# Edge and node loops written out in full, with the edge gathers and scatters indexed straight from the full index tables

A Trainium2 kernel in raw Bass, reviewed for correctness before it was run.

## The reference

~~~python
import numpy as np
import jax
import jax.numpy as jnp
def _softmax(x, axis=-1):
    return jax.nn.softmax(x, axis=axis)
def _gelu(x):
    return jax.nn.gelu(x, approximate=True)
def _silu(x):
    return jax.nn.silu(x)
def _sigmoid(x):
    return jax.nn.sigmoid(x)
def _layernorm(x, axis=-1, eps=1e-05):
    m = jnp.mean(x, axis=axis, keepdims=True)
    v = jnp.var(x, axis=axis, keepdims=True)
    return (x - m) / jnp.sqrt(v + eps)
def _scatter_add(tgt, idx, src, axis=0):
    return tgt.at[idx].add(src)
def _segment_sum(src, seg, n):
    return jax.ops.segment_sum(src, seg, n)
kernel_name = 'mk_gnn_resnorm_d4_gnn_r64_34cb14'
def setup_inputs(seed: int=0):
    np.random.seed(seed)
    _w = jnp.asarray
    def _rec_inputs():
        import jax
        import jax.numpy as jnp
        _gk = jax.random.key(seed)
        x = -0.0003713 + 1 * jax.random.normal(jax.random.fold_in(_gk, 1), (100000, 128), jnp.float32)
        src = jax.random.randint(jax.random.fold_in(_gk, 2), (50000,), 0, 100000, jnp.int32)
        dst = jnp.minimum((100000 * jax.random.uniform(jax.random.fold_in(_gk, 3), (50000,)) ** 2.0).astype(jnp.int32), 99999)
        _o = jnp.argsort(dst, stable=True)
        src = src[_o]
        dst = dst[_o]
        edge_attr_64 = 0.000167468 + 1.0002 * jax.random.normal(jax.random.fold_in(_gk, 12), (50000, 64), jnp.float32)
        edge_type_64 = jax.random.randint(jax.random.fold_in(_gk, 14), (50000,), 0, 64, jnp.int32)
        edge_weight1 = jax.random.uniform(jax.random.fold_in(_gk, 15), (50000, 1), jnp.float32, 0.0, 0.999998)
        return (x, src, dst, edge_attr_64, edge_type_64, edge_weight1)
    x, src, dst, edge_attr_64, edge_type_64, edge_weight1 = _rec_inputs()
    def _L0_gnn_setup():
        import jax, jax.numpy as jnp
        import numpy as np
        N_NODES = 100000
        N_EDGES = 10000
        HID = 128
        EDGE_D = 64
        GLOB_D = 64
        LN_EPS = 1e-05
        def _linear(x, W, b):
            return x @ W.T + b
        key = jax.random.key(seed)
        ks = jax.random.split(key, 16)
        s = lambda d: 1.0 / np.sqrt(d)
        inp = {'node_state': jax.random.normal(ks[0], (N_NODES, HID), jnp.float32), 'edge_index': jax.random.randint(ks[1], (2, N_EDGES), 0, N_NODES, jnp.int64), 'edge_state': jax.random.normal(ks[2], (N_EDGES, EDGE_D), jnp.float32), 'global_state': jax.random.normal(ks[3], (GLOB_D,), jnp.float32), 'Wm1': jax.random.uniform(ks[4], (HID, HID + EDGE_D + GLOB_D), jnp.float32, -s(HID + EDGE_D + GLOB_D), s(HID + EDGE_D + GLOB_D)), 'bm1': jnp.zeros((HID,), jnp.float32), 'Wm2': jax.random.uniform(ks[5], (HID, HID), jnp.float32, -s(HID), s(HID)), 'bm2': jnp.zeros((HID,), jnp.float32), 'Wu1': jax.random.uniform(ks[6], (HID, HID + HID + GLOB_D), jnp.float32, -s(HID + HID + GLOB_D), s(HID + HID + GLOB_D)), 'bu1': jnp.zeros((HID,), jnp.float32), 'Wu2': jax.random.uniform(ks[7], (HID, HID), jnp.float32, -s(HID), s(HID)), 'bu2': jnp.zeros((HID,), jnp.float32), 'ln_g': jnp.ones((HID,), jnp.float32), 'ln_b': jnp.zeros((HID,), jnp.float32)}
        return inp
    _L0_gnn_all = _L0_gnn_setup()
    _L0_gnn_in = {k: v for k, v in _L0_gnn_all.items() if k in ('global_state', 'Wm1', 'bm1', 'Wm2', 'bm2', 'Wu1', 'bu1', 'Wu2', 'bu2', 'ln_g', 'ln_b')}
    del _L0_gnn_all
    def _L1_gnn_setup():
        import jax, jax.numpy as jnp
        import numpy as np
        N_NODES = 50000
        N_EDGES = 12500
        NIN = 128
        NOUT = 128
        NHEAD = 4
        HEAD_DIM = NOUT // NHEAD
        NEG_SLOPE = 0.2
        key = jax.random.key(seed)
        k1, k2, k3, k4, k5 = jax.random.split(key, 5)
        x = jax.random.normal(k1, (N_NODES, NIN), dtype=jnp.float32)
        edge_index = jax.random.randint(k2, (2, N_EDGES), 0, N_NODES, dtype=jnp.int64)
        W = jax.random.normal(k3, (NIN, NOUT), dtype=jnp.float32) / np.sqrt(NIN)
        att_src = jax.random.normal(k4, (NHEAD, HEAD_DIM), dtype=jnp.float32) / np.sqrt(HEAD_DIM)
        att_dst = jax.random.normal(k5, (NHEAD, HEAD_DIM), dtype=jnp.float32) / np.sqrt(HEAD_DIM)
        bias = jnp.zeros((NOUT,), dtype=jnp.float32)
        return {'x': x, 'edge_index': edge_index, 'W': W, 'att_src': att_src, 'att_dst': att_dst, 'bias': bias}
    _L1_gnn_all = _L1_gnn_setup()
    _L1_gnn_in = {k: v for k, v in _L1_gnn_all.items() if k in ('W', 'att_src', 'att_dst', 'bias')}
    del _L1_gnn_all
    def _L2_gnn_setup():
        import jax, jax.numpy as jnp
        import numpy as np
        N_NODES = 50000
        N_EDGES = 12500
        IN_DIM = 128
        OUT_DIM = 128
        NUM_RELS = 64
        NUM_BASES = 4
        key = jax.random.key(seed)
        ks = jax.random.split(key, 8)
        feat = jax.random.normal(ks[0], (N_NODES, IN_DIM), dtype=jnp.float32)
        src = jax.random.randint(ks[1], (N_EDGES,), 0, N_NODES)
        dst = jax.random.randint(ks[2], (N_EDGES,), 0, N_NODES)
        etype = jax.random.randint(ks[3], (N_EDGES,), 0, NUM_RELS)
        norm = jax.random.uniform(ks[4], (N_EDGES, 1), dtype=jnp.float32)
        v_b = jax.random.normal(ks[5], (NUM_BASES, IN_DIM, OUT_DIM), dtype=jnp.float32) * (2.0 / np.sqrt(IN_DIM + OUT_DIM))
        a_rb = jax.random.normal(ks[6], (NUM_RELS, NUM_BASES), dtype=jnp.float32) * (2.0 / np.sqrt(NUM_RELS + NUM_BASES))
        loop_weight = jax.random.normal(ks[7], (IN_DIM, OUT_DIM), dtype=jnp.float32) * (2.0 / np.sqrt(IN_DIM + OUT_DIM))
        return {'feat': feat, 'src': src, 'dst': dst, 'etype': etype, 'norm': norm, 'v_b': v_b, 'a_rb': a_rb, 'loop_weight': loop_weight}
    _L2_gnn_all = _L2_gnn_setup()
    _L2_gnn_in = {k: v for k, v in _L2_gnn_all.items() if k in ('v_b', 'a_rb', 'loop_weight')}
    del _L2_gnn_all
    def _L3_gnn_setup():
        import jax, jax.numpy as jnp
        import numpy as np
        N, E, C = (50000, 9375, 128)
        def _spline_conv(x, src, dst, u, W, root, b):
            n = x.shape[0]
            h0 = x @ W[0]
            h1 = x @ W[1]
            msg = (1.0 - u) * h0[src] + u * h1[src]
            agg = jax.ops.segment_sum(msg, dst, num_segments=n)
            deg = jax.ops.segment_sum(jnp.ones((src.shape[0],), msg.dtype), dst, num_segments=n)
            agg = agg / jnp.maximum(deg, 1.0)[:, None]
            return agg + x @ root + b
        key = jax.random.key(seed)
        ks = jax.random.split(key, 9)
        s = 1.0 / np.sqrt(C)
        return {'x': jax.random.normal(ks[0], (N, C), jnp.float32), 'edge_index': jax.random.randint(ks[1], (2, E), 0, N, jnp.int32), 'edge_attr': jax.random.uniform(ks[2], (E, 1), jnp.float32), 'W1': jax.random.normal(ks[3], (2, C, C), jnp.float32) * s, 'root1': jax.random.normal(ks[4], (C, C), jnp.float32) * s, 'b1': jax.random.normal(ks[5], (C,), jnp.float32) * 0.01, 'W2': jax.random.normal(ks[6], (2, C, C), jnp.float32) * s, 'root2': jax.random.normal(ks[7], (C, C), jnp.float32) * s, 'b2': jax.random.normal(ks[8], (C,), jnp.float32) * 0.01}
    _L3_gnn_all = _L3_gnn_setup()
    _L3_gnn_in = {k: v for k, v in _L3_gnn_all.items() if k in ('W1', 'root1', 'b1', 'W2', 'root2', 'b2')}
    del _L3_gnn_all
    return {'x': x, 'src': src, 'dst': dst, 'edge_attr_64': edge_attr_64, 'edge_type_64': edge_type_64, 'edge_weight1': edge_weight1, 'L0_gnn_global_state': _L0_gnn_in['global_state'], 'L0_gnn_Wm1': _L0_gnn_in['Wm1'], 'L0_gnn_bm1': _L0_gnn_in['bm1'], 'L0_gnn_Wm2': _L0_gnn_in['Wm2'], 'L0_gnn_bm2': _L0_gnn_in['bm2'], 'L0_gnn_Wu1': _L0_gnn_in['Wu1'], 'L0_gnn_bu1': _L0_gnn_in['bu1'], 'L0_gnn_Wu2': _L0_gnn_in['Wu2'], 'L0_gnn_bu2': _L0_gnn_in['bu2'], 'L0_gnn_ln_g': _L0_gnn_in['ln_g'], 'L0_gnn_ln_b': _L0_gnn_in['ln_b'], 'L1_gnn_W': _L1_gnn_in['W'], 'L1_gnn_att_src': _L1_gnn_in['att_src'], 'L1_gnn_att_dst': _L1_gnn_in['att_dst'], 'L1_gnn_bias': _L1_gnn_in['bias'], 'L2_gnn_v_b': _L2_gnn_in['v_b'], 'L2_gnn_a_rb': _L2_gnn_in['a_rb'], 'L2_gnn_loop_weight': _L2_gnn_in['loop_weight'], 'L3_gnn_W1': _L3_gnn_in['W1'], 'L3_gnn_root1': _L3_gnn_in['root1'], 'L3_gnn_b1': _L3_gnn_in['b1'], 'L3_gnn_W2': _L3_gnn_in['W2'], 'L3_gnn_root2': _L3_gnn_in['root2'], 'L3_gnn_b2': _L3_gnn_in['b2']}
def reference(x, src, dst, edge_attr_64, edge_type_64, edge_weight1, L0_gnn_global_state, L0_gnn_Wm1, L0_gnn_bm1, L0_gnn_Wm2, L0_gnn_bm2, L0_gnn_Wu1, L0_gnn_bu1, L0_gnn_Wu2, L0_gnn_bu2, L0_gnn_ln_g, L0_gnn_ln_b, L1_gnn_W, L1_gnn_att_src, L1_gnn_att_dst, L1_gnn_bias, L2_gnn_v_b, L2_gnn_a_rb, L2_gnn_loop_weight, L3_gnn_W1, L3_gnn_root1, L3_gnn_b1, L3_gnn_W2, L3_gnn_root2, L3_gnn_b2):
    import jax
    import jax.numpy as jnp
    def _L0_gnn_ref(node_state, edge_index, edge_state, global_state, Wm1, bm1, Wm2, bm2, Wu1, bu1, Wu2, bu2, ln_g, ln_b):
        import jax, jax.numpy as jnp
        import numpy as np
        N_NODES = 100000
        N_EDGES = 10000
        HID = 128
        EDGE_D = 64
        GLOB_D = 64
        LN_EPS = 1e-05
        def _linear(x, W, b):
            return x @ W.T + b
        src, dst = (edge_index[0], edge_index[1])
        num_nodes = node_state.shape[0]
        num_edges = edge_state.shape[0]
        g_edges = jnp.broadcast_to(global_state[None, :], (num_edges, GLOB_D))
        msg_in = jnp.concatenate([node_state[src], edge_state, g_edges], axis=-1)
        messages = _linear(jax.nn.relu(_linear(msg_in, Wm1, bm1)), Wm2, bm2)
        aggregated = jax.ops.segment_sum(messages, dst, num_segments=num_nodes)
        degree = jax.ops.segment_sum(jnp.ones((num_edges,), node_state.dtype), dst, num_segments=num_nodes)
        aggregated = aggregated / jnp.maximum(degree, 1.0)[:, None]
        g_nodes = jnp.broadcast_to(global_state[None, :], (num_nodes, GLOB_D))
        upd_in = jnp.concatenate([node_state, aggregated, g_nodes], axis=-1)
        delta = _linear(jax.nn.relu(_linear(upd_in, Wu1, bu1)), Wu2, bu2)
        h = node_state + delta
        mu = jnp.mean(h, axis=-1, keepdims=True)
        var = jnp.mean(jnp.square(h - mu), axis=-1, keepdims=True)
        return (h - mu) * jax.lax.rsqrt(var + LN_EPS) * ln_g + ln_b
    def _L1_gnn_ref(x, edge_index, W, att_src, att_dst, bias):
        import jax, jax.numpy as jnp
        import numpy as np
        N_NODES = 50000
        N_EDGES = 12500
        NIN = 128
        NOUT = 128
        NHEAD = 4
        HEAD_DIM = NOUT // NHEAD
        NEG_SLOPE = 0.2
        N = x.shape[0]
        xp = (x @ W).reshape(N, NHEAD, HEAD_DIM)
        a_src = jnp.einsum('nhc,hc->nh', xp, att_src)
        a_dst = jnp.einsum('nhc,hc->nh', xp, att_dst)
        loops = jnp.arange(N, dtype=edge_index.dtype)
        src = jnp.concatenate([edge_index[0], loops])
        dst = jnp.concatenate([edge_index[1], loops])
        e = jax.nn.leaky_relu(a_src[src] + a_dst[dst], NEG_SLOPE)
        m = jax.ops.segment_max(e, dst, num_segments=N)
        e = jnp.exp(e - m[dst])
        s = jax.ops.segment_sum(e, dst, num_segments=N)
        alpha = e / s[dst]
        msg = alpha[:, :, None] * xp[src]
        out = jax.ops.segment_sum(msg, dst, num_segments=N)
        return out.reshape(N, NOUT) + bias
    def _L2_gnn_ref(feat, src, dst, etype, norm, v_b, a_rb, loop_weight):
        import jax, jax.numpy as jnp
        import numpy as np
        N_NODES = 50000
        N_EDGES = 12500
        IN_DIM = 128
        OUT_DIM = 128
        NUM_RELS = 64
        NUM_BASES = 4
        num_nodes = feat.shape[0]
        num_bases = v_b.shape[0]
        h_b = jnp.einsum('ni,bio->nbo', feat, v_b)
        coef = a_rb[etype]
        msg = coef[:, 0:1] * h_b[src, 0]
        for b in range(1, num_bases):
            msg = msg + coef[:, b:b + 1] * h_b[src, b]
        msg = msg * norm
        agg = jax.ops.segment_sum(msg, dst, num_segments=num_nodes)
        h = agg + feat @ loop_weight
        return jax.nn.relu(h)
    def _L3_gnn_ref(x, edge_index, edge_attr, W1, root1, b1, W2, root2, b2):
        import jax, jax.numpy as jnp
        import numpy as np
        N, E, C = (50000, 9375, 128)
        def _spline_conv(x, src, dst, u, W, root, b):
            n = x.shape[0]
            h0 = x @ W[0]
            h1 = x @ W[1]
            msg = (1.0 - u) * h0[src] + u * h1[src]
            agg = jax.ops.segment_sum(msg, dst, num_segments=n)
            deg = jax.ops.segment_sum(jnp.ones((src.shape[0],), msg.dtype), dst, num_segments=n)
            agg = agg / jnp.maximum(deg, 1.0)[:, None]
            return agg + x @ root + b
        src, dst = (edge_index[0], edge_index[1])
        h = _spline_conv(x, src, dst, edge_attr, W1, root1, b1)
        return _spline_conv(h, src, dst, edge_attr, W2, root2, b2)
    edge_index = jnp.stack([src, dst])
    x = _layernorm(x + _L0_gnn_ref(x, edge_index, edge_attr_64, L0_gnn_global_state, L0_gnn_Wm1, L0_gnn_bm1, L0_gnn_Wm2, L0_gnn_bm2, L0_gnn_Wu1, L0_gnn_bu1, L0_gnn_Wu2, L0_gnn_bu2, L0_gnn_ln_g, L0_gnn_ln_b), axis=-1)
    x = _layernorm(x + _L1_gnn_ref(x, edge_index, L1_gnn_W, L1_gnn_att_src, L1_gnn_att_dst, L1_gnn_bias), axis=-1)
    x = _layernorm(x + _L2_gnn_ref(x, src, dst, edge_type_64, edge_weight1, L2_gnn_v_b, L2_gnn_a_rb, L2_gnn_loop_weight), axis=-1)
    x = _layernorm(x + _L3_gnn_ref(x, edge_index, edge_weight1, L3_gnn_W1, L3_gnn_root1, L3_gnn_b1, L3_gnn_W2, L3_gnn_root2, L3_gnn_b2), axis=-1)
    return x
_drawn_inputs = setup_inputs
def setup_inputs(seed=0):
    import zlib
    import numpy as np
    out = dict(_drawn_inputs(seed))
    spreads = {'L0_gnn_bm1': (0.0, 2.0),
     'L0_gnn_bm2': (0.0, 2.0),
     'L0_gnn_bu1': (0.0, 0.273),
     'L0_gnn_bu2': (0.0, 0.1),
     'L0_gnn_ln_g': (1.0, 0.2),
     'L0_gnn_ln_b': (0.0, 0.1),
     'L1_gnn_bias': (0.0, 0.1)}
    factors = {'edge_attr_64': 8.0,
     'L0_gnn_Wm1': 6.457,
     'L0_gnn_Wm2': 5.242,
     'L3_gnn_b1': 6.455,
     'L3_gnn_b2': 8.0}
    for name, (base, spread) in spreads.items():
        noise = np.random.default_rng([zlib.crc32(name.encode()), seed]).standard_normal(out[name].shape)
        drawn = base * np.exp(spread * noise) if base else spread * noise
        out[name] = jnp.asarray(drawn.astype(out[name].dtype))
    for name, factor in factors.items():
        out[name] = (out[name] * factor).astype(out[name].dtype)
    return out
~~~

## The kernel before

This version passed the check below.

Parts that the change does not touch are left out, as marked.

~~~python
from contextlib import ExitStack
import concourse.bass as bass
from concourse import mybir
F32 = mybir.dt.float32
BF16 = mybir.dt.bfloat16
I32 = mybir.dt.int32
ALU = mybir.AluOpType
ACT = mybir.ActivationFunctionType
AX = mybir.AxisListType
P = 128
C = 128
N = 100000
TILES = 392
RING = 7
ET = 2 * RING
ESTEPS = TILES // ET
ED = 64
RELS = 64
BASES = 4
HEADS = 4
HD = C // HEADS
RB = 8
BLOCK = P * RB
BLOCKS = -(-N // BLOCK)
G = C + HEADS
W = 136
HEAD = N
ROWS = -(-(N + P) // BLOCK) * BLOCK
AWAY = float(1 << 22)
PAD_DST = 1 << 21
LOW = 1.0e30
LN_EPS = 1e-5
FIELDS = 4
SORT_COLS = 14
def up_to(eng, sem, count, per=1):
    if isinstance(count, int) and count <= 0:
        return
    eng.wait_ge(sem, count * per)
def edge_steps(eng, body):
    body(0)
    with eng.Fori(1, ESTEPS - 1) as i:
        body(i)
    body(ESTEPS - 1)
def pipeline(eng, slots, *stages):
    def turn(k, u, i):
        for lag, stage, *more in stages:
            b = k - lag
            if not isinstance(b, int) or 0 <= b < BLOCKS + sum(more):
                stage(b, (u - lag) % slots, i + (u - lag) // slots)
    furthest = max(lag + sum(more) for lag, _, *more in stages)
    start, stop = -(-(furthest + slots) // slots), BLOCKS // slots
    for k in range(start * slots):
        turn(k, k % slots, k // slots)
    with eng.Fori(start, stop) as i:
        for u in range(slots):
            turn(i * slots + u, u, i)
    for k in range(stop * slots, BLOCKS + furthest):
        turn(k, k % slots, k // slots)
def block_rows(block):
    return min(block * BLOCK, N - BLOCK) if isinstance(block, int) else block * BLOCK
def rows_of(table, block, width):
    return table[bass.ds(block_rows(block), BLOCK), :].rearrange("(p j) f -> p (j f)", p=P)
class Chain:
    def __init__(self, eng, sem, per):
        self.eng, self.sem, self.per, self.k, self.item = eng, sem, per, 0, 0
    def start(self, item):
        self.item, self.k = item, 0
    def step(self, instruction):
        self.k += 1
        assert self.k <= self.per
        instruction.then_inc(self.sem, 1)
    def settle(self):
        self.eng.wait_ge(self.sem, self.item * self.per + self.k)
    def __call__(self, instruction):
        self.step(instruction)
        self.settle()
def build(nc, D, out):
    with ExitStack() as ctx:
        _build(nc, D, out, ctx)
def _build(nc, D, out, ctx):
    def sb(name, shape, dt=F32, c=ctx):
        return c.enter_context(nc.sbuf_tensor(name, shape, dt))
    def sem(name):
        return ctx.enter_context(nc.semaphore(name))
    class Phase:
        def __init__(self, name):
            self.name, self.sems = name, []
        def __call__(self, what):
            self.sems.append(nc.alloc_semaphore(name=f"{self.name}_{what}"))
            return self.sems[-1]
# ... lines 91 to 94 left out
    AGG = nc.dram_tensor("AGG", [ROWS, W], F32).ap()
    X1 = nc.dram_tensor("X1", [N, C], F32).ap()
    X2 = nc.dram_tensor("X2", [N, C], F32).ap()
    X3 = nc.dram_tensor("X3", [N, C], F32).ap()
    HT = nc.dram_tensor("HT", [N, C], F32).ap()
    head_rows = AGG[HEAD:HEAD + P, :]
    EDGES = nc.dram_tensor("EDGES", [P * TILES, FIELDS], I32).ap()
    ATTRS = nc.dram_tensor("ATTRS", [P * TILES, ED], F32).ap()
    K = {}
# ... lines 104 to 111 left out
    weight("wu2", C, C); weight("gstate", 64, 1); weight("bm1", C, 1); weight("bu1", C, 1)
    one3 = sb("one3", [3, P], BF16)
    bm2_parts = sb("bm2_parts", [3, C + 1], BF16)
    bu2_parts = sb("bu2_parts", [3, 4 * C], BF16)
    gat_parts = sb("gat_parts", [3, C + HEADS], BF16)
    gat_parts3 = sb("gat_parts3", [3, 3 * (C + HEADS)], BF16)
    weight("vb", C, BASES * C); weight("loop", C, C)
    weight("sw1", C, 2 * C); weight("root1", C, C); weight("sw2", C, 2 * C); weight("root2", C, C)
    K["wgat"] = sb("w_gat", [C, C + HEADS])
    K["wdst"] = sb("w_dst", [C, HEADS])
    K["wnode"] = sb("w_node", [C, C + HEADS])
    K["atts"] = sb("w_atts", [C, C]); K["attd"] = sb("w_attd", [C, C])
    K["arb"] = sb("w_arb", [P, BASES * RELS])
    for name in ("bm2", "bu2", "ln_g", "ln_b", "gbias", "sb1", "sb2"):
        K[name] = sb("r_" + name, [P, C])
    src = sb("src", [P, TILES], I32)
    dsti = sb("dsti", [P, TILES], I32)
    dst_gather = sb("dst_gather", [P, TILES], I32)
    target = sb("target", [P, TILES], I32)
    keep = sb("keep", [P, TILES])
    reset = sb("reset", [P, TILES])
    etype = sb("etype", [P, TILES])
    eweight = sb("eweight", [P, TILES])
    eweight1 = sb("eweight1", [P, TILES])
    coef = sb("coef", [P, TILES, BASES])
    invdeg = sb("invdeg", [P, BLOCKS, RB])
    bias_m = sb("bias_m", [C, 1])
    bias_u = sb("bias_u", [C, 1])
    half = sb("half", [P, 2 * RB])
    iota_r = sb("iota_r", [P, RELS])
    t_index = sb("t_index", [P, 1], I32)
    h_index = sb("h_index", [P, 1], I32)
    seam = {n: sb("seam_" + n, [P, P]) for n in ("tt", "th", "ht", "hh")}
    src_now = [sb(f"src_now{h}", [P, RING], I32) for h in range(2)]
    dst_now = [sb(f"dst_now{h}", [P, RING], I32) for h in range(2)]
    target_now = [sb(f"target_now{h}", [P, RING], I32) for h in range(2)]
    xs = [sb(f"xs{q}", [P, C]) for q in range(RING)]
    acc = [sb(f"acc{q}", [P, W]) for q in range(RING)]
    hrow = sb("hrow", [P, W])
    trow = sb("trow", [P, W])
    psum = [ctx.enter_context(nc.psum_tensor(f"bank{i}", [P, 512], F32)) for i in range(8)]
    dstf = sb("dstf", [P, TILES])
    etypei = sb("etypei", [P, TILES], I32)
    shift_up = sb("shift_up", [P, P])
    shift_down = sb("shift_down", [P, P])
    unsorted = sb("unsorted", [1, 1], I32)
    edges_in, made, order_steps, order_pe = sem("edges_in"), sem("made"), sem("order_steps"), sem("order_pe")
    with ExitStack() as c0:
        falls = sb("falls", [P, TILES], c=c0)
        ends = sb("ends", [P, 6], c=c0)
        block = c0.enter_context(nc.Block())
        @block.sync
        def _(sp):
            for o, i in ((src, D["src"]), (dsti, D["dst"]), (etypei, D["etype"]), (eweight, D["eweight"])):
                sp.dma_start(o[:, :], i).then_inc(edges_in, 16)
        @block.gpsimd
        def _(pool):
            mats = ((K["ident"], 0), (shift_up, -1), (shift_down, 1))
            for m, _ in mats:
                pool.memset(m[:, :], 0.0).then_inc(made, 1)
            pool.wait_ge(made, 3)
            for m, base in mats:
                pool.affine_select(out=m[:, :], in_=m[:, :], compare_op=ALU.not_equal, fill=1.0,
                                   base=base, pattern=[[-1, P]], channel_multiplier=1).then_inc(made, 1)
        @block.vector
        def _(dve):
            n = [0]
            def link(ins):
                n[0] += 1
# ... lines 181 to 201 left out
    sorting = Phase("sort")
    with ExitStack() as c0:
        steps, on, sent_rows, row_in = sorting("steps"), sorting("on"), sorting("sent_rows"), sorting("row_in")
        iotas, counted, ranked, now_ready = sorting("iotas"), sorting("counted"), sorting("ranked"), sorting("now_ready")
        row = sb("sort_row", [P, TILES], c=c0)
        bound = sb("sort_bound", [P, TILES], c=c0)
        rank = sb("sort_rank", [P, TILES], c=c0)
        ranki = sb("sort_ranki", [P, TILES], I32, c0)
        grid = sb("sort_grid", [P, SORT_COLS, TILES], c=c0)
        counts = sb("sort_counts", [P, SORT_COLS], c=c0)
        earlier = sb("sort_earlier", [P, SORT_COLS, TILES], c=c0)
        tile_no = sb("sort_tile_no", [P, TILES], c=c0)
        runs_ = sb("sort_runs", [P, P], c=c0)
        packed = sb("sort_packed", [P, TILES * FIELDS], I32, c0)
        now = sb("sort_now", [P, 1], I32, c0)
        now_fields = sb("sort_fields", [P, FIELDS], I32, c0)
        now_attrs = sb("sort_attrs", [P, ED], c=c0)
        rowi = sb("sort_rowi", [P, TILES], I32, c0)
        block = c0.enter_context(nc.Block())
        @block.gpsimd
        def _(pool):
            def settle(sem_, value):
                pool.wait_ge(sem_, value)
                pool.sem_inc(on, 1)
            n_unsorted = pool.value_load(unsorted[0:1, 0:1], min_val=0, max_val=P * TILES)
            with pool.If(n_unsorted > 0):
                pool.iota(tile_no[:, :], [[1, TILES]], base=0, channel_multiplier=0,
                          allow_small_or_imprecise_dtypes=True).then_inc(iotas, 1)
                pool.iota(runs_[:, :], [[1, P]], base=0, channel_multiplier=-1,
                          allow_small_or_imprecise_dtypes=True).then_inc(iotas, 1)
                with pool.Fori(0, P) as r:
                    pool.dma_start(rowi[:, :], D["dst"][bass.ds(r, 1), :].to_broadcast([P, TILES])).then_inc(row_in, 16)
                    settle(counted, r + 1)
                settle(ranked, 1)
                with pool.Fori(0, TILES) as t:
                    pool.dma_start(now_attrs[:, :], D["eattr"][:, bass.ds(t * ED, ED)]).then_inc(row_in, 16)
                    pool.tensor_copy(now[:, :], ranki[:, bass.ds(t, 1)]).then_inc(now_ready, 1)
                    pool.tensor_copy(now_fields[:, :], packed[:, bass.ds(t * FIELDS, FIELDS)]).then_inc(now_ready, 1)
                    settle(now_ready, t * 2 + 2)
                    settle(row_in, t * 16 + (16 * P + 16))
                    at = bass.IndirectOffsetOnAxis(ap=now[:, 0:1], axis=0)
                    pool.indirect_dma_start(EDGES, at, now_fields[:, :], None).then_inc(sent_rows, 16)
                    pool.indirect_dma_start(ATTRS, at, now_attrs[:, :], None).then_inc(sent_rows, 16)
                    settle(sent_rows, t * 32 + 32)
                pool.dma_start(packed[:, :], EDGES.rearrange("(p t) f -> p (t f)", p=P)).then_inc(sent_rows, 16)
            with pool.Else():
                pool.sem_inc(on, 1)
        @block.vector
        def _(dve):
# ... lines 251 to 259 left out
            with dve.If(n_unsorted > 0):
# ... lines 261 to 270 left out
                with dve.Fori(0, P) as r:
                    k = [0]
                    def link_r(ins):
                        k[0] += 1
                        ins.then_inc(steps, 1)
                        dve.wait_ge(steps, r * per + (before + k[0]))
                    dve.wait_ge(row_in, r * 16 + 16)
                    link_r(dve.tensor_copy(row[:, :], rowi[:, :]))
# ... lines 279 to 299 left out
    with ExitStack() as c0:
        ZB = 7
# ... lines 302 to 317 left out
        def _(act):
            act.wait_ge(const_done, 1)
            dst = AGG.rearrange("(b p j) f -> p b (j f)", p=P, j=RB)
            for b in range(0, ROWS // BLOCK, ZB):
                act.dma_start(dst[:, b:b + ZB, :],
                              zero[:, :].unsqueeze(1).to_broadcast([P, ZB, RB * W])).then_inc(zeroed, 16)
            act.wait_ge(zeroed, 16 * (ROWS // BLOCK // ZB))
        @block.gpsimd
        def _(pool):
# ... lines 327 to 331 left out
        def _(dve):
# ... lines 333 to 337 left out
            nc.vector.memset(zero[:, :], 0.0).then_inc(const_done, 1)
            for u in range(RING):
                link(dve.memset(acc[u][:, :], 0.0))
            link(dve.memset(half[:, :], -0.5))
            link(dve.memset(one3[:, :], 1.0))
            inhead, notend, a, b = [t[:, :] for t in tf]
            link(dve.tensor_copy(etype[:, :], etypei[:, :]))
            link(dve.tensor_scalar(eweight1[:, :], eweight[:, :], -1.0, 1.0, ALU.mult, ALU.add))
            link(dve.tensor_scalar(a, dstf[:, :], float(N - 1), None, ALU.min))
            link(dve.tensor_copy(dst_gather[:, :], a))
            link(dve.memset(keep[:, 0:1], 0.0))
            link(dve.tensor_tensor(keep[:, 1:], dstf[:, 1:], dstf[:, :-1], ALU.is_equal))
            link(dve.tensor_scalar(reset[:, :], keep[:, :], -1.0, LOW, ALU.add, ALU.mult))
            link(dve.tensor_scalar(inhead, dstf[:, :], dstf[:, 0:1], None, ALU.is_equal))
            link(dve.memset(tf[1][:, TILES - 1:], 1.0))
            link(dve.tensor_copy(tf[1][:, 0:TILES - 1], keep[:, 1:]))
# ... lines 354 to 357 left out
            link(dve.scalar_tensor_tensor(b, notend, AWAY, a, ALU.mult, ALU.add))
            link(dve.tensor_copy(target[:, :], b))
            df, dl, e1, e2, dl1, pl, nl = [cols[:, k:k + 1] for k in range(7)]
            link(dve.tensor_copy(df, dstf[:, 0:1]))
            link(dve.tensor_copy(dl, dstf[:, TILES - 1:]))
            dve.tensor_scalar(dl1, dl, 1.0, None, ALU.add).then_inc(cols_ready, 1)
            dve.wait_ge(prep_pe, 1)
            link(dve.tensor_scalar(pl, psum[2][:, 0:1], -1.0, None, ALU.add))
            link(dve.tensor_scalar(nl, psum[2][:, 1:2], -1.0, None, ALU.add))
            link(dve.tensor_tensor(e1, dl, nl, ALU.is_equal))
            link(dve.scalar_tensor_tensor(e2, e1, AWAY, dl, ALU.mult, ALU.add))
# ... lines 369 to 372 left out
            link(dve.tensor_copy(h_index[:, :], e2))
            link(dve.tensor_scalar(seam["tt"][:, :], K["ones"][:, :], dl, None, ALU.mult))
            dve.tensor_scalar(seam["hh"][:, :], K["ones"][:, :], df, None, ALU.mult).then_inc(cols_ready, 1)
            dve.wait_ge(prep_pe, 2)
            link(dve.tensor_scalar(seam["th"][:, :], psum[0][:, 128:256], dl, None, ALU.is_equal))
            link(dve.tensor_scalar(seam["ht"][:, :], psum[0][:, 0:128], df, None, ALU.is_equal))
            link(dve.tensor_scalar(seam["tt"][:, :], psum[0][:, 0:128], dl, None, ALU.is_equal))
            link(dve.tensor_scalar(seam["hh"][:, :], psum[0][:, 128:256], df, None, ALU.is_equal))
            dve.wait_ge(w_in, 16 * n_w)
            link(dve.tensor_copy(bm2_parts[:, C:], K["ident"][0:3, 0:1]))
# ... lines 383 to 392 left out
                    link(dve.scalar_tensor_tensor(whole, part, K["ident"][0:3, k:k + 1], whole, ALU.mult, ALU.add))
                    link(dve.tensor_tensor(rest, rest, part, ALU.subtract))
                for o_ in o:
                    link(dve.tensor_copy(o_, whole))
            for name, o in (("atts", K["wgat"][:, C:]), ("attd", K["wdst"][:, :])):
                link(dve.tensor_tensor(K[name][:, :], K["wgat"][:, 0:C], K[name][:, :], ALU.mult))
                link(dve.tensor_reduce(o, K[name][:, :].rearrange("p (h d) -> p h d", h=HEADS), AX.X, ALU.add))
            link(dve.tensor_tensor(K["wnode"][:, C:], K["wgat"][:, C:], K["wdst"][:, :], ALU.add))
            link(dve.tensor_copy(K["wnode"][:, 0:C], K["wgat"][:, 0:C]))
            dve.wait_ge(prep_pe, 3)
            link(dve.tensor_tensor(bias_m[:, :], K["bm1"][:, :], psum[1][:, 0:1], ALU.add))
            link(dve.tensor_tensor(bias_u[:, :], K["bu1"][:, :], psum[1][:, 1:2], ALU.add))
        @block.tensor
        def _(pe):
            pe.wait_ge(cols_ready, 1)
            pe.matmul(psum[2][:, 0:1], shift_down[:, :], cols[:, 4:5], start=True, stop=True)
            pe.matmul(psum[2][:, 1:2], shift_up[:, :], cols[:, 4:5], start=True, stop=True).then_inc(prep_pe, 1)
            pe.wait_ge(cols_ready, 2)
            pe.matmul(psum[0][:, 0:128], seam["tt"][:, :], K["ident"][:, :], start=True, stop=True)
            pe.matmul(psum[0][:, 128:256], seam["hh"][:, :], K["ident"][:, :],
                      start=True, stop=True).then_inc(prep_pe, 1)
            pe.wait_ge(w_in, 16 * n_w)
            pe.matmul(psum[1][:, 0:1], K["wm1g"][:, :], K["gstate"][:, :], start=True, stop=True)
            pe.matmul(psum[1][:, 1:2], K["wu1g"][:, :], K["gstate"][:, :],
                      start=True, stop=True).then_inc(prep_pe, 1)
    def edge_phase(name, kind, table):
        own = Phase(name)
        edges(name, kind, table, own)
        own.end()
    def edges(name, kind, table, s):
        two = kind == "gat"
        got = [s(f"got{q}") for q in range(RING)]
        sent = [s(f"sent{q}") for q in range(RING)]
        idx_ready, pool_on = s("idx_ready"), s("pool_on")
        turned, xt_ready = s("turned"), s("xt_ready")
        acc_ready, msg_ready = s("acc_ready"), s("msg_ready")
        c = ExitStack()
        with c:
            xt = [sb(f"{name}_xt{k}", [P, 2 * C], c=c) for k in range(2)]
            if two:
                xd = [sb(f"{name}_xd{q}", [P, C], c=c) for q in range(RING)]
                small = sb(f"{name}_small", [P, 8, HEADS], c=c)
                diff = [sb(f"{name}_diff{k}", [P, 2, HEADS], c=c) for k in range(2)]
                part = [sb(f"{name}_part{k}", [P, 2, HEADS], c=c) for k in range(2)]
                scaled = sb(f"{name}_scaled", [P, C], c=c)
                weighed = sb(f"{name}_weighed", [P, C], c=c)
                diff_ready, part_ready = s("diff_ready"), s("part_ready")
            if kind == "mlp":
                ea = [sb(f"{name}_ea{h}", [P, ET // 2 * ED], c=c) for h in range(2)]
                zt = [sb(f"{name}_zt{k}", [P, C], c=c) for k in range(2)]
                onehot = sb(f"{name}_onehot", [P, ET, RELS], c=c)
                prod = sb(f"{name}_prod", [P, ET, RELS], c=c)
                ea_got = [s(f"ea_got{h}") for h in range(2)]
                eat_ready, hid_ready, zt_ready = s("eat_ready"), s("hid_ready"), s("zt_ready")
            step_sem = s("dve_steps")
            msg_read = s("msg_read") if kind == "bases" else acc_ready
            run = [sb(f"{name}_run{k}", [P, C], c=c) for k in range(2)]
            block = c.enter_context(nc.Block())
            LAG = 1 if kind == "mlp" else 0
            LAG_SUM = 2 if kind == "mlp" else 0
            if kind == "mlp":
                @block.sync
                def _(sp):
                    def load_from(attributes):
                        def body(i):
                            for h in range(2):
                                up_to(sp, turned, i * ET - ET + (h + 1) * RING if not isinstance(i, int) or i else 0)
                                sp.dma_start(ea[h][:, :], attributes[:, bass.ds(i * (ET * ED) + h * (RING * ED), RING * ED)])\
                                  .then_inc(ea_got[h], 16)
                        edge_steps(sp, body)
                    n_unsorted = sp.value_load(unsorted[0:1, 0:1], min_val=0, max_val=P * TILES)
                    with sp.If(n_unsorted > 0):
                        load_from(ATTRS.rearrange("(p t) d -> p (t d)", p=P))
                    with sp.Else():
                        load_from(D["eattr"])
            @block.gpsimd
            def _(pool):
                def gather(h, q):
                    pool.indirect_dma_start(xs[q][:, :], None, table, bass.IndirectOffsetOnAxis(
                        ap=src_now[h][:, q:q + 1], axis=0)).then_inc(got[q], 16)
                    if two:
                        pool.indirect_dma_start(xd[q][:, :], None, table, bass.IndirectOffsetOnAxis(
                            ap=dst_now[h][:, q:q + 1], axis=0)).then_inc(got[q], 16)
                def copy_index(o, table_, t):
                    pool.tensor_copy(o[:, :], table_[:, bass.ds(t, RING)]).then_inc(idx_ready, 1)
                per = 3 if two else 2
                copy_index(src_now[0], src, 0)
                if two:
                    copy_index(dst_now[0], dst_gather, 0)
                pool.wait_ge(idx_ready, per - 1)
                for q in range(RING):
                    gather(0, q)
                def body(i):
                    for h in range(2):
                        last = isinstance(i, int) and i == ESTEPS - 1 and h == 1
                        for q in range(RING):
                            t = i * ET + h * RING + q
                            pool.wait_ge(acc_ready, t + 1)
                            pool.sem_inc(pool_on, 1)
                            if q == 0:
                                copy_index(target_now[h], target, t)
                                if not last:
                                    copy_index(src_now[1 - h], src, t + RING)
                                    if two:
                                        copy_index(dst_now[1 - h], dst_gather, t + RING)
                                pool.wait_ge(idx_ready, per - 1 + (i * 2 + h) * per + (1 if last else per))
                                pool.sem_inc(pool_on, 1)
                            pool.indirect_dma_start(AGG, bass.IndirectOffsetOnAxis(ap=target_now[h][:, q:q + 1], axis=0),
                                                    acc[q][:, :], None, bounds_check=ROWS - 1, oob_is_err=False)\
                                .then_inc(sent[q], 16)
                            if not last:
                                gather(1 - h, q)
                edge_steps(pool, body)
                for q in range(RING):
                    pool.wait_ge(sent[q], 16 * 2 * ESTEPS)
            per_got = 32 if two else 16
            @block.tensor
            def _(pe):
                def turn(i, u, t):
                    k, q = u % 2, u % RING
                    pe.wait_ge(got[q], (i * 2 + u // RING + 1) * per_got)
                    up_to(pe, xt_ready, t - 1)
                    if kind == "mlp":
                        up_to(pe, eat_ready, t - 1)
                        pe.wait_ge(ea_got[u // (ET // 2)], (i + 1) * 16)
                        v = u % (ET // 2)
                        pe.transpose(psum[k][:, 0:C], xs[q][:, :], K["ident"][:, :])
                        pe.transpose(psum[6 + k][0:ED, 0:C], ea[u // (ET // 2)][:, v * ED:(v + 1) * ED],
                                     K["ident"][:, :]).then_inc(turned, 1)
                    elif two:
                        pe.transpose(psum[k][:, 0:C], xs[q][:, :], K["ident"][:, :])
                        pe.transpose(psum[k][:, C:2 * C], xd[q][:, :], K["ident"][:, :]).then_inc(turned, 1)
                    else:
                        pe.transpose(psum[k][:, 0:C], xs[q][:, :], K["ident"][:, :]).then_inc(turned, 1)
                def hidden(u, t):
                    k = u % 2
                    pe.wait_ge(xt_ready, t + 1)
                    pe.wait_ge(eat_ready, t + 1)
                    up_to(pe, zt_ready, t - 1)
                    pe.matmul(psum[2 + k][:, 0:C], K["wm1x"][:, :], xt[k][:, 0:C], start=True, stop=False)
                    pe.matmul(psum[2 + k][:, 0:C], K["wm1e"][:, :], xt[k][0:ED, C:2 * C],
                              start=False, stop=True).then_inc(hid_ready, 1)
                def message(u, t):
                    k = u % 2
                    x_t = xt[k]
                    pe.wait_ge(zt_ready if kind == "mlp" else xt_ready, t + 1)
                    up_to(pe, msg_read, t - 1)
                    if kind == "mlp":
                        pe.matmul(psum[4 + k][:, 0:C + 1], one3[:, :], bm2_parts[:, :], start=True, stop=False)
                        pe.matmul(psum[4 + k][:, 0:C], zt[k][:, :], K["wm2"][:, :],
                                  start=False, stop=True).then_inc(msg_ready, 1)
                    elif two:
                        pe.matmul(psum[4 + k][:, 0:C + HEADS], one3[:, :], gat_parts[:, :], start=True, stop=False)
                        pe.matmul(psum[4 + k][:, 0:C + HEADS], x_t[:, 0:C], K["wgat"][:, :], start=False, stop=False)
                        pe.matmul(psum[4 + k][:, C:C + HEADS], x_t[:, C:2 * C], K["wdst"][:, :],
                                  start=False, stop=True).then_inc(msg_ready, 1)
                    else:
                        w = K["vb"] if kind == "bases" else K["sw1"] if kind == "spline1" else K["sw2"]
                        n = BASES * C if kind == "bases" else 2 * C
                        pe.matmul(psum[4 + k][:, 0:n], x_t[:, 0:C], w[:, :], start=True, stop=True).then_inc(msg_ready, 1)
                turn(0, 0, 0)
                def body(i):
                    for u in range(ET):
                        t = i * ET + u
                        if u + 1 < ET:
                            turn(i, u + 1, t + 1)
                        elif not (isinstance(i, int) and i == ESTEPS - 1):
                            turn(i + 1, 0, t + 1)
                        if kind == "mlp":
                            hidden(u, t)
                        if not (isinstance(t, int) and t < LAG):
                            message(u - LAG, t - LAG)
                edge_steps(pe, body)
                if LAG:
                    message(ET - 1, TILES - 1)
            @block.scalar
            def _(act):
                def relu(u, t):
# ... lines 571 to 573 left out
                    act.activation(zt[k][:, :], psum[2 + k][:, 0:C], ACT.Relu,
                                   bias=bias_m[:, 0:1]).then_inc(zt_ready, 1)
                def body(i):
                    for u in range(ET):
                        t, k = i * ET + u, u % 2
                        act.wait_ge(turned, t + 1)
                        up_to(act, hid_ready if kind == "mlp" else msg_ready, t - 1)
                        n = 2 * C if two else C
                        act.activation(xt[k][:, 0:n], psum[k][:, 0:n], ACT.Copy).then_inc(xt_ready, 1)
                        if kind == "mlp" and not (isinstance(t, int) and t < LAG):
                            relu(u - LAG, t - LAG)
                        if two:
                            act.wait_ge(diff_ready, t + 1)
                            up_to(act, acc_ready, t - 1)
                            act.activation(part[k][:, :, :], diff[k][:, :, :], ACT.Exp).then_inc(part_ready, 1)
                edge_steps(act, body)
                if LAG:
                    relu(ET - 1, TILES - 1)
            @block.vector
            def _(dve):
                steps = {"mlp": 10, "gat": 9, "bases": 3, "spline1": 2, "spline2": 2}[kind]
                link = Chain(dve, step_sem, steps)
                def column(tensor, t):
                    return tensor[:, bass.ds(t, 1)]
                def coefficients(i, n):
                    lo = bass.ds(i * ET, ET)
                    b = (n - 1) // 2
                    link.start(i)
                    link.k = n
                    if n == 0:
                        link(dve.tensor_tensor(onehot[:, :, :], etype[:, lo].unsqueeze(2).to_broadcast([P, ET, RELS]),
                                               iota_r[:, :].unsqueeze(1).to_broadcast([P, ET, RELS]), ALU.is_equal))
                    elif n == 9:
                        link(dve.tensor_tensor(coef[:, lo, :], coef[:, lo, :],
                                               eweight[:, lo].unsqueeze(2).to_broadcast([P, ET, BASES]), ALU.mult))
                    elif n % 2:
                        link(dve.tensor_tensor(prod[:, :, :], onehot[:, :, :], K["arb"][:, b * RELS:(b + 1) * RELS]
                                               .unsqueeze(1).to_broadcast([P, ET, RELS]), ALU.mult))
                    else:
                        link(dve.tensor_reduce(coef[:, lo, b], prod[:, :, :], AX.X, ALU.add))
                def body(i):
                    for u in range(ET):
                        t, k = i * ET + u, u % 2
# ... lines 617 to 626 left out
                def add(i, u, t):
# ... lines 628 to 637 left out
                    if kind == "mlp":
                        dve.scalar_tensor_tensor(now[:, 0:C + 1], before[:, 0:C + 1], column(keep, t),
                                                 msg[:, 0:C + 1], ALU.mult, ALU.add).then_inc(acc_ready, 1)
                    elif kind != "gat":
                        link(dve.scalar_tensor_tensor(run[1][:, :], msg[:, 0:C], column(eweight1, t), run[0][:, :],
                                                      ALU.mult, ALU.add))
                        dve.scalar_tensor_tensor(now[:, 0:C], msg[:, C:2 * C], column(eweight, t), run[1][:, :],
                                                 ALU.mult, ALU.add).then_inc(acc_ready, 1)
                    else:
                        e2, e, m_in = small[:, 0, :], small[:, 1, :], small[:, 2, :]
# ... lines 648 to 663 left out
                        link(dve.tensor_tensor(heads(weighed[:, :]), heads(msg[:, 0:C]), spread(new), ALU.mult))
                        dve.tensor_tensor(now[:, 0:C], scaled[:, :], weighed[:, :], ALU.add).then_inc(acc_ready, 1)
                def weigh_bases(i, u, t):
                    msg, o = psum[4 + u % 2], run[u % 2][:, :]
                    dve.wait_ge(msg_ready, t + 1)
                    for b in range(BASES):
                        m, cf = msg[:, b * C:(b + 1) * C], coef[:, bass.ds(t, 1), b]
                        if b == 0:
                            dve.tensor_scalar(o, m, cf, None, ALU.mult).then_inc(step_sem, 1)
                            if not (isinstance(t, int) and t == 0):
                                add_bases(i, u - 1, t - 1)
# ... lines 675 to 678 left out
                def add_bases(i, u, t):
# ... lines 680 to 683 left out
                    dve.scalar_tensor_tensor(acc[q][:, 0:C], acc[(q - 1) % RING][:, 0:C], column(keep, t), run[u % 2][:, :],
                                             ALU.mult, ALU.add).then_inc(acc_ready, 1)
                edge_steps(dve, body)
                if kind == "bases":
# ... lines 688 to 693 left out
        with c:
# ... lines 695 to 708 left out
            def _(pe):
# ... lines 710 to 719 left out
                pe.matmul(psum[0][:, 0:width], seam["ht"][:, :], hrow[:, 0:width],
                          start=False, stop=True).then_inc(joined, 1)
            @block.vector
            def _(dve):
# ... lines 724 to 770 left out
            def _(pool):
                pool.wait_ge(copied, 2 if two else 1)
                pool.wait_ge(loaded, 16)
                for row, index in ((trow, t_index), (hrow, h_index)):
                    pool.indirect_dma_start(AGG, bass.IndirectOffsetOnAxis(ap=index[:, 0:1], axis=0), row[:, :], None,
                                            bounds_check=ROWS - 1, oob_is_err=False).then_inc(written, 16)
                pool.wait_ge(written, 32)
    def node_phase(name, kind, x_in, x_res, x_out):
# ... lines 779 to 781 left out
    def nodes(name, kind, x_in, x_res, x_out, s):
        mlp, gat, res, norm = kind == "mlp", kind == "gat", kind == "spline2", kind != "spline1"
        SLOTS = 6
# ... lines 785 to 806 left out
        with c:
            def ring(what, width, n=SLOTS):
                return [sb(f"{name}_{what}{u}", [P, width], c=c) for u in range(n)]
            X, A, Y = ring("X", RB * C), ring("A", RB * W), ring("Y", RB * C)
            if res:
                B = ring("B", RB * C)
            if res:
                R = ring("R", RB * C)
            xt = [ring(f"xt{k}_", 512, 2) for k in range(2)]
            if mlp:
                at = [ring(f"at{k}_", 512, 2) for k in range(2)]
                rt = [ring(f"rt{k}_", 512, 2) for k in range(2)]
                L = ring("L", RB * C)
# ... lines 820 to 826 left out
            ROUND = 2 * RB if mlp else RB
# ... lines 828 to 840 left out
            GAT_ROWS = ((0, 3), (3, 3), (6, 2))
            gat_bank = lambda u, g, n: psum[2 + 3 * (u % 2) + g][:, 0:n * G].rearrange("p (r w) -> p r w", w=G)
            out_bank = lambda u, h: (6 if mlp or u % 2 == 0 else 2) + h
            OUT = L if mlp else Y
            ACT_ROWS = 5 if mlp else RB
            @block.sync
            def _(sp):
                def load_a(b, u, i):
                    up_to(sp, a_turned if mlp else a_used, b - SLOTS + 1, 2 if mlp else 1)
                    sp.dma_start(A[u][:, :], rows_of(AGG, b, W)).then_inc(a_got[u], 16)
                def load_x(b, u, i):
                    if mlp:
# ... lines 853 to 875 left out
                for u in range(SLOTS):
                    sp.wait_ge(stored[u], 16 * ((BLOCKS - 1 - u) // SLOTS + 1))
            @block.gpsimd
            def _(pool):
# ... lines 880 to 1215 left out
def _layout(x, src, dst, edge_attr_64, edge_type_64, edge_weight1, L0_gnn_global_state, L0_gnn_Wm1, L0_gnn_bm1,
# ... lines 1217 to 1225 left out
    A = np.asarray
# ... lines 1227 to 1239 left out
def kernel(**inputs):
# ... lines 1241 to 1244 left out
    D = {k: nc.dram_tensor("in_" + k, v.shape, mybir.dt.from_np(v.dtype), kind="ExternalInput").ap()
         for k, v in arrays.items()}
    out = nc.dram_tensor("out_x", [N, C], F32, kind="ExternalOutput").ap()
# ... lines 1248 to 1251 left out
~~~

## The change

The change removes the run-time `Fori` loops from `edge_steps` and `pipeline`, so every edge step and every node block is emitted with Python integers and no branches or register arithmetic. With static tile numbers, the GPSIMD queue can pass `src[:, t:t + 1]`, `dst_gather[:, t:t + 1]` and `target[:, t:t + 1]` directly to the indirect DMAs. The staging buffers `src_now`, `dst_now` and `target_now`, their Pool copies, and the semaphores `idx_ready` and `pool_on` are therefore dropped. The work and its order on each engine are meant to stay the same.

~~~diff
--- before.py
+++ after.py
@@ -36,26 +36,19 @@
     if isinstance(count, int) and count <= 0:
         return
     eng.wait_ge(sem, count * per)
 def edge_steps(eng, body):
-    body(0)
-    with eng.Fori(1, ESTEPS - 1) as i:
+    for i in range(ESTEPS):
         body(i)
-    body(ESTEPS - 1)
 def pipeline(eng, slots, *stages):
     def turn(k, u, i):
         for lag, stage, *more in stages:
             b = k - lag
             if not isinstance(b, int) or 0 <= b < BLOCKS + sum(more):
                 stage(b, (u - lag) % slots, i + (u - lag) // slots)
     furthest = max(lag + sum(more) for lag, _, *more in stages)
     start, stop = -(-(furthest + slots) // slots), BLOCKS // slots
-    for k in range(start * slots):
-        turn(k, k % slots, k // slots)
-    with eng.Fori(start, stop) as i:
-        for u in range(slots):
-            turn(i * slots + u, u, i)
-    for k in range(stop * slots, BLOCKS + furthest):
+    for k in range(BLOCKS + furthest):
         turn(k, k % slots, k // slots)
 def block_rows(block):
     return min(block * BLOCK, N - BLOCK) if isinstance(block, int) else block * BLOCK
 def rows_of(table, block, width):
@@ -141,11 +134,8 @@
     iota_r = sb("iota_r", [P, RELS])
     t_index = sb("t_index", [P, 1], I32)
     h_index = sb("h_index", [P, 1], I32)
     seam = {n: sb("seam_" + n, [P, P]) for n in ("tt", "th", "ht", "hh")}
-    src_now = [sb(f"src_now{h}", [P, RING], I32) for h in range(2)]
-    dst_now = [sb(f"dst_now{h}", [P, RING], I32) for h in range(2)]
-    target_now = [sb(f"target_now{h}", [P, RING], I32) for h in range(2)]
     xs = [sb(f"xs{q}", [P, C]) for q in range(RING)]
     acc = [sb(f"acc{q}", [P, W]) for q in range(RING)]
     hrow = sb("hrow", [P, W])
     trow = sb("trow", [P, W])
@@ -422,9 +412,8 @@
     def edges(name, kind, table, s):
         two = kind == "gat"
         got = [s(f"got{q}") for q in range(RING)]
         sent = [s(f"sent{q}") for q in range(RING)]
-        idx_ready, pool_on = s("idx_ready"), s("pool_on")
         turned, xt_ready = s("turned"), s("xt_ready")
         acc_ready, msg_ready = s("acc_ready"), s("msg_ready")
         c = ExitStack()
         with c:
@@ -466,44 +455,25 @@
                     with sp.Else():
                         load_from(D["eattr"])
             @block.gpsimd
             def _(pool):
-                def gather(h, q):
+                def gather(t):
+                    q = t % RING
                     pool.indirect_dma_start(xs[q][:, :], None, table, bass.IndirectOffsetOnAxis(
-                        ap=src_now[h][:, q:q + 1], axis=0)).then_inc(got[q], 16)
+                        ap=src[:, t:t + 1], axis=0)).then_inc(got[q], 16)
                     if two:
                         pool.indirect_dma_start(xd[q][:, :], None, table, bass.IndirectOffsetOnAxis(
-                            ap=dst_now[h][:, q:q + 1], axis=0)).then_inc(got[q], 16)
-                def copy_index(o, table_, t):
-                    pool.tensor_copy(o[:, :], table_[:, bass.ds(t, RING)]).then_inc(idx_ready, 1)
-                per = 3 if two else 2
-                copy_index(src_now[0], src, 0)
-                if two:
-                    copy_index(dst_now[0], dst_gather, 0)
-                pool.wait_ge(idx_ready, per - 1)
-                for q in range(RING):
-                    gather(0, q)
-                def body(i):
-                    for h in range(2):
-                        last = isinstance(i, int) and i == ESTEPS - 1 and h == 1
-                        for q in range(RING):
-                            t = i * ET + h * RING + q
-                            pool.wait_ge(acc_ready, t + 1)
-                            pool.sem_inc(pool_on, 1)
-                            if q == 0:
-                                copy_index(target_now[h], target, t)
-                                if not last:
-                                    copy_index(src_now[1 - h], src, t + RING)
-                                    if two:
-                                        copy_index(dst_now[1 - h], dst_gather, t + RING)
-                                pool.wait_ge(idx_ready, per - 1 + (i * 2 + h) * per + (1 if last else per))
-                                pool.sem_inc(pool_on, 1)
-                            pool.indirect_dma_start(AGG, bass.IndirectOffsetOnAxis(ap=target_now[h][:, q:q + 1], axis=0),
-                                                    acc[q][:, :], None, bounds_check=ROWS - 1, oob_is_err=False)\
-                                .then_inc(sent[q], 16)
-                            if not last:
-                                gather(1 - h, q)
-                edge_steps(pool, body)
+                            ap=dst_gather[:, t:t + 1], axis=0)).then_inc(got[q], 16)
+                for t in range(RING):
+                    gather(t)
+                for t in range(TILES):
+                    q = t % RING
+                    pool.wait_ge(acc_ready, t + 1)
+                    pool.indirect_dma_start(AGG, bass.IndirectOffsetOnAxis(ap=target[:, t:t + 1], axis=0),
+                                            acc[q][:, :], None, bounds_check=ROWS - 1, oob_is_err=False)\
+                        .then_inc(sent[q], 16)
+                    if t + RING < TILES:
+                        gather(t + RING)
                 for q in range(RING):
                     pool.wait_ge(sent[q], 16 * 2 * ESTEPS)
             per_got = 32 if two else 16
             @block.tensor
~~~

## The check

The check is the build for the chip, then a run in the instruction-level simulator with its race detector on. The run must end, and the outputs must be finite and agree with the reference within bounds. The ways it can end:

A. it passes
B. a data race: two accesses to the same memory (SBUF, PSUM or DRAM) that nothing orders, a PSUM bank conflict among them
C. a semaphore race: a wait that different increments can meet, or an increment or clear that is not ordered with a wait and can change what the wait sees
D. deadlock or hang: instructions wait on each other for ever, whether the build finds the cycle, the simulator stops, or the run times out
E. NaN or inf turns up in an output or on the way
F. wrong values: finite, but they differ from the reference by more than the check allows
G. a read of memory that was never written or still holds another tile's data, or an access out of bounds
H. the build refuses the kernel: no space, an operand or instruction that the hardware rules do not allow, or a check of the builder such as low-precision accumulation
I. the chip stops the program with an error

## The review, before the run

**Ring `xs[q]`, `xd[q]` (highest risk).** `gather(t + RING)` overwrites the slot that tile `t` used. Pool first runs `pool.wait_ge(acc_ready, t + 1)`. That increment comes from the last DVE operation of tile `t`, behind the message matmul, behind ACT's copy (`act.wait_ge(turned, t + 1)`), behind the PE transposes that read `xs[q]` and `xd[q]`. So the slot is free. The old code hung the gather on the same wait.

**Removal of `pool.sem_inc(pool_on, 1)`.** This is the place that deserves the least trust. A wait now sits directly before an indirect DMA, and the following gathers rely on queue order behind it. The version that passed already did this with static waits. `pool.wait_ge(idx_ready, per - 1)` stood before 7 or 14 gathers, and `pool.wait_ge(loaded, 16)` stands before the two seam scatters. No visible wait reads `pool_on`. Its use fits loop waits with register values, which no longer exist in this path.

**Index tables.**
- `src`, `dst_gather` and `target` are written in earlier `nc.Block()`s and by no visible line of an edge phase. The old Pool copies read them under the same block ordering.
- A `[P, 1]` column of a `[P, 392]` int32 tile has the same form as the old column of a `[P, 7]` tile, with a different row pitch.
- Dropping the staging tiles also drops their write-after-read hazard.

**`got[q]`.** PE waits for `(i * 2 + u // RING + 1) * per_got`. With `t = 14i + u` this is `(t // 7 + 1)` times 16 or 32. Each gather of slot `q` adds exactly that, and the next gather into the slot cannot issue before PE has consumed the last. The final value is 56·16 = 896, or 56·32 = 1792 for `gat`.

**`sent[q]`.** There are 392 / 7 = 56 scatters per slot, so 896. The final wait is `16 * 2 * ESTEPS` = 16·56 = 896.

**Pool trip counts.** 7 first gathers plus those with `t + 7 < 392` give 392 in all. The old `last` branch also skipped gathers for the last seven tiles. The order scatter `t`, then gather `t + 7`, is unchanged. PE looks one tile ahead and the ring holds seven, so no new cycle appears.

**`edge_steps`.** `i` runs 0..27. The integer paths were already used at `body(0)` and `body(27)`. The guards `i == ESTEPS - 1`, `t < LAG` and `t == 0` fire only at the ends. The `ea` load waits for `turned` at `14(i - 1) + 7(h + 1)`, the same formula, inside both the `If` and the `Else`.

**`Chain` waits.** `item * per + k` is now constant. The last old body already used the largest values as constants, so no new range is reached.

**`pipeline`.** `BLOCKS` = 98. The old head, loop and tail covered `0 .. BLOCKS + furthest - 1` once; the new range does too. With `SLOTS` = 6 the loop ended at 96, so the overlapping last block already ran with an integer. `block_rows` gives `min(b * 1024, 98976)`, equal to `b * 1024` for `b` ≤ 96. `start, stop` are unused and harmless.

**PSUM.** Banks are still chosen by `u % 2` or by slot. ET = 14 and SLOTS = 6 are even, so parity carries across steps as before, and no PE, ACT or DVE wait was edited.

**Space and semaphores.** Six small tiles and two semaphores per edge phase go away. The visible code has no remaining use of the removed names.

**Numerics and first writes.** The same operations run on the same operands in the same order. `acc` is still cleared and the scatter bounds check stays.

**Program size.** Unrolling gives something of the order of 10^5 or more instructions. The dynamic count is about what the simulator already executed. Build time is the remaining doubt.

Chances: A 80%, B 6%, C 2%, D 5%, E 1%, F 1%, G 1%, H 3%, I 1%.

Forecast: A.

## The result

The version passed the check. It also gave the right result on a Trainium2 chip.

## Which parts matter

Each of these was run through the same check:

- the change without its part at lines 40 to 43 (from `body(0)`) of the kernel before: passed the check
- the change without its part at lines 52 to 57 (from `for k in range(start * slots):`) of the kernel before: passed the check

## Why

**What the runs decide.** The full change passed. It also passed with the old `edge_steps` kept, and with the old `pipeline` kept. In the first of those runs PE, ACT, DVE and the attribute loads still loop with `Fori`, while Pool is already written out. So the new Pool order holds against both forms of the other engines. The old Pool code with an unrolled `edge_steps` is not run.

**The gather ring.** Seven `xs` slots serve 392 tiles. After the prologue, the gather of tile t + 7 follows `pool.wait_ge(acc_ready, t + 1)` in the Pool queue. DVE raises `acc_ready` only at the end of tile t, after the message matmul, ACT's copy into `xt` and the PE transposes that read `xs[q]`, and in `gat` `xd[q]` too. The slot is therefore free. With no such wait ahead of it, the gather would write a slot that PE may not have read yet, which is a race. The wait has one tile of slack: for t ≥ 1 PE issues the transposes of tile t before the message matmul of tile t - 1, so `acc_ready` at t already stands behind them.

**The scatter.** The same wait lets the scatter read `acc[q]` only after DVE has finished it. A wait for `t` instead of `t + 1` would let the DMA read the row while DVE writes it. DVE's own release of `acc[q]` lies in lines left out, and the diff does not touch it.

**Gather counts.** PE waits for `(i * 2 + u // RING + 1) * per_got`, which is (t // 7 + 1) times 16 or 32. Each slot receives 56 gathers, or 56 pairs in `gat`. The two DMAs of a pair share `got[q]`. The DMA skill page on why a DMA increments its semaphore by 16 warns that two DMAs in flight on one semaphore can meet a partial wait early. Here the wait is for the sum of both, and the next pair cannot issue until PE has used this one, so no partial count can stand in.

**Ends of the loops.** The guard `if t + RING < TILES` replaces `last`. There are 7 first gathers and 385 later ones, 392 in all. Without the guard, `src[:, t:t + 1]` would run past column 391. The scatters give 56 · 16 = 896 per slot, which the final wait `16 * 2 * ESTEPS` equals with `ESTEPS` = 28.

**Index operands.** The staging tiles existed to give the DMA a static column while the tile number was a loop value. With `t` an integer, `src`, `dst_gather` and `target` serve directly. `dst_gather` and `target` are written in the preparation block and `src` before it. No visible line of an edge phase writes them, so there is nothing left to order inside the phase.

**Node blocks.** For integer `k` and six slots (`SLOTS`; the calls of `pipeline` lie in lines left out), the slot is (k − lag) mod 6 and the round is floor((k − lag) / 6), for any lag. The old head, loop and tail covered the same range once, with `stop` = 16 and the tail from 96. Of blocks 0 to 97, `block_rows` clamps only block 97, to row 98976. A range stopping at `BLOCKS` would have dropped the lagging stages of the last blocks.

**What is not settled.** `pool_on` has no visible reader. The pass shows that its increments are not needed in the new straight-line code. It does not show why they stood after the waits in the old code, nor whether looped waits need them. `settle` in the sort phase still keeps that form. No run shows the effect on speed or build time.

## On a chip

The version also gave the right result on a Trainium2 chip, which supports its correctness for this input but does not prove it for every timing. Nothing shown says how the longer instruction streams behave in time there. That DMA completion timing cannot break the gathers rests on the code, which waits for the full sum on `got[q]`, together with the DMA skill page's account of the increments.

## The review in hindsight

The forecast was right. The step that decided it was the ring argument: `pool.wait_ge(acc_ready, t + 1)` stands behind every reader of `xs[q]` and `xd[q]`, and the old gather hung on the same wait. The counts for `got[q]` and `sent[q]`, 896 and 1792, then closed the semaphores with real numbers.

The place named as least trusted, the removal of `pool_on`, was argued from code: the old version already had static waits directly before indirect DMAs without it, as with `idx_ready` and `loaded`. The run agrees. The remark that its use "fits loop waits with register values" stays a guess that no run tests.

There are two small gaps. The review counts the scatters but never says that the same wait orders the scatter's read of `acc[q]` after DVE's write. The program size, "of the order of 10^5 or more instructions", is an estimate without a count behind it.

## What to carry to other kernels

When run-time loops are written out in full, check that the new range covers the old head, loop and tail exactly once, lagging stages included, and that guards on the first and last trip still fire where they did. When staging copies and their semaphores go away, find the wait that still frees each ring slot before it is refilled, and recount the increments per slot against the final waits. Where two DMAs can be in flight together on one semaphore, a wait that guards either must be for the running total, with the full increment of both.
